# A change to a kernel

A Trainium2 kernel in raw Bass. Each change is traced through the code before it is run; then its result is given, and at the end why.

## The inputs

From the reference program:

~~~python
kernel_name = 'mk_adaln_d2_jaxref_r8_f7e1dc'
~~~

The reference program's inputs, by name, type and shape:

~~~text
L0_attn_hidden_states: float32 [2, 1024, 256]
L0_attn_in_proj_w: float32 [1024, 256]
L0_attn_conv_w: float32 [512, 4]
L0_attn_conv_b: float32 [512]
L0_attn_x_proj_w: float32 [48, 512]
L0_attn_dt_proj_w: float32 [512, 16]
L0_attn_dt_proj_b: float32 [512]
L0_attn_A_log: float32 [512, 16]
L0_attn_D: float32 [512]
L0_attn_out_proj_w: float32 [256, 512]
L0_ffn_router_w: float32 [8, 256]
L0_ffn_gate_w: float32 [8, 688, 256]
L0_ffn_up_w: float32 [8, 688, 256]
L0_ffn_down_w: float32 [8, 256, 688]
L0_c: float32 [2, 256]
L0_wmod: float32 [256, 1536]
L1_attn_Wq: float32 [3, 256, 256]
L1_attn_Wk: float32 [3, 256, 256]
L1_attn_Wv: float32 [3, 256, 256]
L1_attn_fc_w: float32 [256, 256]
L1_attn_fc_b: float32 [256]
L1_ffn_norm1_w: float32 [256]
L1_ffn_norm2_w: float32 [256]
L1_ffn_wq: float32 [256, 2048]
L1_ffn_wk: float32 [256, 512]
L1_ffn_wv: float32 [256, 512]
L1_ffn_wo: float32 [2048, 256]
L1_ffn_gate_w: float32 [256, 8]
L1_ffn_w1: float32 [8, 256, 512]
L1_ffn_w3: float32 [8, 256, 512]
L1_ffn_w2: float32 [8, 512, 256]
L1_c: float32 [2, 256]
L1_wmod: float32 [256, 1536]
~~~

## The kernel

This version passes the check below. Parts that the changes do not touch are left out, as marked.

~~~python
from contextlib import ExitStack, contextmanager
import numpy as np
import concourse.bass as bass
from concourse import mybir
P = 128
F32 = mybir.dt.float32
BF16 = mybir.dt.bfloat16
F32R = mybir.dt.float32r
I32 = mybir.dt.int32
U32 = mybir.dt.uint32
ALU = mybir.AluOpType
ACT = mybir.ActivationFunctionType
AX_X = mybir.AxisListType.X
B, L, D = 2, 1024, 256
NT = B * L // P
TB = L // P
KC = D // P
EPS = 1e-5
DI, NS, DTR, DC = 512, 16, 16, 4
CD = DI // P
EXP = 8
SLOT_TILES = 2 * NT + EXP - 1
AH = 3
H, KV, HD = 16, 4, 128
REP = H // KV
SA, CA, GA, SB, CB, GB = range(6)
class Own:
    def __init__(self, eng, sem):
        self.eng, self.sem, self.base, self.n = eng, sem, 0, 0
    def mark(self, ins):
        ins.then_inc(self.sem, 1)
        self.n += 1
    def wait(self):
        self.eng.wait_ge(self.sem, self.base + self.n)
# ... lines 35 to 38 left out
    def turn(self, i, count, per):
        base, n = self.base, self.n
        self.base, self.n = base + n + i * per, 0
        yield
        assert self.n == per, self.n
        self.base, self.n = base, n + count * per
def ds(i, n=1):
    return bass.ds(i, n)
# ... lines 47 to 49 left out
def flat(ap):
    return ap.rearrange("p a b -> p (a b)")
def dve_rstd(dve, own, src, nrm, g, turn, rms):
    st, mean, var, sd, rstd, t = nrm
# ... lines 54 to 65 left out
    dve.tensor_scalar(var[:, :], var[:, :], EPS, None, ALU.add).then_inc(g.s_var, 1)
    dve.wait_ge(g.s_sd, g.norms + turn)
# ... lines 68 to 72 left out
def act_sqrt(act, nrm, g, turn):
    st, mean, var, sd, rstd, t = nrm
    act.wait_ge(g.s_var, g.norms + turn)
    act.activation(sd[:, :], var[:, :], ACT.Sqrt).then_inc(g.s_sd, 1)
# ... lines 77 to 79 left out
def over(ap, n):
    p, d = ap.shape
    return ap.rearrange("p (a d) -> p a d", a=1).to_broadcast([p, n, d])
def modvec(mod, b, which):
    return mod[:, ds(b), ds(which * D, D)].rearrange("p a d -> p (a d)")
def modulation(nc, g, layer, c_in, wmod, first=None):
    ctx = ExitStack()
    with ctx:
        sb = lambda n, s, d=F32: ctx.enter_context(nc.sbuf_tensor(f"m{layer}_{n}", s, d))
        sem = lambda n: ctx.enter_context(nc.semaphore(f"m{layer}_{n}"))
        cT, sc, w = sb("cT", [P, KC, B]), sb("sc", [P, KC, B]), sb("w", [P, KC, 6 * D])
        sign, size = sb("sign", [P, B, 2, D]), sb("size", [P, B, 2, D])
        s_in, s_silu, s_mm, s_raw = g.mod_sems
        s_own = sem("own")
        LOADED = 16 * (B * KC + 1)
        mod, ps = g.mod, g.ps
        block = ctx.enter_context(nc.Block())
        @block.sync
        def _(sp):
            with nc.allow_non_contiguous_dma(reason="256 values"):
                for b in range(B):
                    for k in range(KC):
                        sp.dma_start(cT[:, k, b:b + 1], c_in[b, k * P:(k + 1) * P].rearrange("(p a) -> p a", a=1)).then_inc(s_in, 16)
            sp.dma_start(w[:, :, :], wmod.rearrange("(k p) n -> p k n", p=P)).then_inc(s_in, 16)
            if first is not None:
                n = first(sp, g.s_io)
                sp.wait_ge(g.s_io, 16 * n)
        if layer == 1:
            @block.gpsimd
            def _(pool):
                for sem_of_layer_0 in g.moe_sems.values():
                    pool.sem_clear(sem_of_layer_0)
        @block.scalar
        def _(act):
            act.wait_ge(s_in, (layer + 1) * LOADED)
            act.activation(sc[:, :, :], cT[:, :, :], ACT.Silu).then_inc(s_silu, 1)
            act_sqrt(act, g.nrm, g, 1)
            for b in range(B):
                act.wait_ge(s_mm, layer * B + b + 1)
                act.activation(mod[:, b, :], ps[:, 4 * b:4 * b + 3, :].rearrange("p a n -> p (a n)"),
                               ACT.Copy).then_inc(s_raw, 1)
        @block.tensor
        def _(pe):
            pe.wait_ge(s_silu, layer + 1)
# ... lines 124 to 130 left out
        def _(dve):
# ... lines 132 to 135 left out
            dve.wait_ge(s_raw, (layer + 1) * B)
# ... lines 137 to 142 left out
            own(dve.tensor_scalar(size[:, :, :, :], size[:, :, :, :], 0.25, None, ALU.max))
            for b in range(B):
                own(dve.scalar_tensor_tensor(v[:, b, 2:6:3, :], sign[:, b, :, :], 1.0, size[:, b, :, :],
                                             ALU.subtract, ALU.mult))
    g.norms += 1
def mamba(nc, g, w_in, conv_w, conv_b, xproj, dtw, dtb, a_log, dskip, w_out):
    ctx = ExitStack()
# ... lines 150 to 410 stand in the diff
    def __call__(self, shape, dtype=F32):
        n = 1
        for s in shape:
            n *= s
        words = n // 2 if dtype == BF16 else n
        v = self.ap[:, self.at:self.at + words]
# ... lines 417 to 431 left out
def moe(nc, g, layer, F, router, gate_w, up_w, down_w, hs=None, norm_w=None, out=None):
    ctx = ExitStack()
    with ctx:
        sb = lambda n, s, d=F32: ctx.enter_context(nc.sbuf_tensor(f"e{layer}_{n}", s, d))
        sem = lambda n: g.moe_sems[n]
        x, mod, ps, ident = g.x, g.mod, g.ps, g.ident
# ... lines 438 to 440 left out
        NF = len(FCH)
        FULL = F // P
        HALF = NF // 2
        S = SLOT_TILES
        W = D + EXP
        RING = 4
# ... lines 447 to 450 left out
        xn = sb("xn", [P, NT, W])
        nrm = norm_buffers(sb, f"e{layer}_n")
# ... lines 453 to 462 left out
        xT, hT = c([2, KC * P]), c([2, NF * P])
# ... lines 464 to 471 left out
        cmpt, idv, id1, pad = c([S, EXP - 1]), c([2, S]), c([S]), c([S])
# ... lines 473 to 490 left out
        res = scr.rearrange("p (a b) -> p a b", a=NT)
        rows = nc.dram_tensor(f"e{layer}_rows", [ROWS + P, W], F32, kind="Internal").ap()
        acc = nc.dram_tensor(f"e{layer}_acc", [ROWS + P, D], F32, kind="Internal").ap()
        s_in, s_acc, s_rows, s_pad = sem("in"), sem("acc"), sem("rows"), sem("pad")
        s_w = [sem(f"w{e}") for e in range(EXP)]
        s_own, s_nrm, s_xn, s_wt = sem("own"), sem("nrm"), sem("xn"), sem("wt")
        s_cols, s_modT, s_res = sem("cols"), sem("modT"), sem("res")
        s_tr, s_xT, s_lg, s_lgT, s_bt = sem("tr"), sem("xT"), sem("lg"), sem("lgT"), sem("bt")
        s_exd, s_ex, s_m, s_rank = sem("exd"), sem("ex"), sem("m"), sem("rank")
        s_oht, s_v0, s_ohs, s_id, s_ids, s_texp = sem("oht"), sem("v0"), sem("ohs"), sem("id"), sem("ids"), sem("texp")
        s_xin = [ctx.enter_context(nc.semaphore(f"e{layer}_xin{r}")) for r in range(RING)]
        s_add = ctx.enter_context(nc.semaphore(f"e{layer}_add"))
        s_xtp, s_xts, s_ws, s_gu, s_sg, s_h = sem("xtp"), sem("xts"), sem("ws"), sem("gu"), sem("sg"), sem("h")
        s_thp, s_hts, s_y, s_ys, s_end = sem("thp"), sem("hts"), sem("y"), sem("ys"), sem("end")
        block = ctx.enter_context(nc.Block())
        NIN = 2 + (norm_w is not None)
        WPER = 16 * (3 + (FULL < NF))
        @block.sync
        def _(sp):
            sp.dma_start(cst[:, :], g.d["moec"]).then_inc(s_in, 16)
            sp.dma_start(rw[:, :, :], router.rearrange("(k p) e -> p k e", p=P)).then_inc(s_in, 16)
            if norm_w is not None:
                sp.dma_start(nwb[:, :], norm_w.rearrange("(a n) -> a n", a=1).to_broadcast([P, D])).then_inc(s_in, 16)
# ... lines 514 to 523 left out
            if hs is None:
                sp.wait_ge(s_xn, 1)
            else:
                sp.wait_ge(s_nrm, NG)
            sp.dma_start(rows[0:ROWS, 0:D].rearrange("(j p) d -> p j d", p=P), xn[:, :, 0:D]).then_inc(s_rows, 16)
            sp.wait_ge(s_wt, 1)
            with nc.allow_non_contiguous_dma(reason="8 weights of a token"):
                sp.dma_start(rows[0:ROWS, D:W].rearrange("(j p) d -> p j d", p=P), xn[:, :, D:W]).then_inc(s_rows, 16)
# ... lines 532 to 544 left out
        def _(pool):
            if hs is not None:
                for b in range(B):
# ... lines 548 to 551 left out
                    ins = pool.tensor_tensor(x[:, v, :], x[:, v, :], res[:, v, :], ALU.add)
# ... lines 553 to 572 left out
        def _(act):
            act_sqrt(act, nrm, g, 1)
            for r in range(NG):
# ... lines 576 to 580 left out
                for k in range(KC):
                    if hs is None:
                        q = (r // (NG // B)) * 2 * KC + k
                        ins = act.activation(xTg[:, r % 2, k, :], ps[:, 2 * (r % 2) + k, :], ACT.Identity,
# ... lines 585 to 625 left out
            def turn(r):
                if r >= 2:
                    pe.wait_ge(s_xT, r - 1)
                pe.wait_ge(s_nrm, r + 1)
                for k in range(KC):
                    for t in range(4):
                        tr = pe.transpose(ps[:, 2 * (r % 2) + k, t * P:(t + 1) * P],
                                          xn[:, 4 * r + t, k * P:(k + 1) * P], ident[:, :])
                tr.then_inc(s_tr, 1)
# ... lines 635 to 853 left out
def attn1(nc, g, wq, wk, wv, fc_w, fc_b):
    ctx = ExitStack()
    with ctx:
        sb = lambda n, s, d=F32: ctx.enter_context(nc.sbuf_tensor(f"a1_{n}", s, d))
        sem = lambda n: ctx.enter_context(nc.semaphore(f"a1_{n}"))
        x, mod, ps, ident = g.x, g.mod, g.ps, g.ident
# ... lines 860 to 862 left out
        nrm = g.nrm
        HI, LO = 0, 1
        THREE = ((HI, HI), (HI, LO), (LO, HI))
        hT = [sb("hT" + half, [P, KC, L], F32R) for half in ("hi", "lo")]
# ... lines 867 to 870 left out
        xn = flat(e[:, :, :]).rearrange("p (a b) -> p a b", a=TB)
        aT = e
        LAG = 2
        RING = LAG + 1
# ... lines 875 to 879 left out
        s_in, s_own, s_xn = sem("in"), sem("own"), sem("xn")
        s_tr, s_hT, s_hl = sem("tr"), sem("hT"), sem("hl")
# ... lines 882 to 886 left out
        s_aT, s_res = sem("aT"), sem("res")
# ... lines 888 to 891 left out
        def pair(i):
            return flat(ps[:, 2 * i:2 * i + 2, :])
# ... lines 894 to 954 left out
            def values(b, h, m):
                at = (b * AH + h) * TB + m
                q = (h * TB + m) % RING
                pe.wait_ge(s_vs, at + 1)
                pe.wait_ge(s_el, at + 1)
                for c in range(KC):
                    for t in range(2):
                        for x_, y_ in THREE:
                            mm = pe.matmul(ps[:, 4 + 2 * c + t, :], vh[x_][:, q, c * P:(c + 1) * P], eh[y_][:, q, t * 512:(t + 1) * 512],
                                           start=(h == 0 and m == 0 and x_ == y_), stop=(h == AH - 1 and m == TB - 1 and x_ == LO))
                mm.then_inc(s_av, 1)
# ... lines 966 to 1099 left out
def attn2(nc, g, hs, norm_w, wq, wk, wv, wo):
    ctx = ExitStack()
    with ctx:
        sb = lambda n, s, d=F32: ctx.enter_context(nc.sbuf_tensor(f"a2_{n}", s, d))
        sem = lambda n: ctx.enter_context(nc.semaphore(f"a2_{n}"))
        x, mod, ps, ident = g.x, g.mod, g.ps, g.ident
        SCALE = 1.0 / float(np.sqrt(HD))
        nrm = norm_buffers(sb, "a2_n")
# ... lines 1108 to 1115 left out
        hT, wh, qT, kT, v, eT = ([
            sb(n + half, shape, F32R) for half in ("hi", "lo")] for n, shape in (
            ("hT", [P, KC, L]), ("wh", [P, KC, WC]), ("qT", [P, REP, L]), ("kT", [P, L]), ("v", [P, TB, HD]), ("eT", [P, 3, REP * P])))
        THREE = ((HI, HI), (HI, LO), (LO, HI))
        e = sb("e", [P, 2, REP, L])
        xn = e[:, 1, 0:2, :].rearrange("p a (b d) -> p (a b) d", d=D)
# ... lines 1122 to 1132 left out
        def pair(i, w=L, p=slice(0, P)):
            return flat(ps[p, 2 * i:2 * i + 2, :])[:, 0:w]
# ... lines 1135 to 1163 left out
        steps = sequence()
# ... lines 1165 to 1174 left out
        bank = {x: (4, 5, 7)[r % 3] for r, x in enumerate(ring)}
# ... lines 1176 to 1238 left out
                        dve.tensor_tensor(eT[LO][:, k % 3, :], ps[:, bank["turn", i, j], :], eT[HI][:, k % 3, :].bitcast(F32),
                                          ALU.subtract).then_inc(s["eTlow"], 1)
# ... lines 1241 to 1363 left out
        def _(pe):
            pe.wait_ge(s["cst"], 1)
            with pe.Fori(0, B) as b:
# ... lines 1367 to 1398 left out
                def body(kv, follows):
# ... lines 1400 to 1402 left out
                    def scores(i, h):
# ... lines 1404 to 1411 left out
                        for t in range(-(-w // 512)):
                            c0, c1 = t * 512, min(w, t * 512 + 512)
                            last = c1 == w
# ... lines 1415 to 1430 left out
                    for what, i, j in steps:
# ... lines 1432 to 1442 left out
                        elif what == "turn":
# ... lines 1444 to 1447 left out
                            for h in range(REP):
                                tr = pe.transpose(ps[:, bank[what, i, j], h * P:(h + 1) * P], e[:, i % 2, h, j * P:(j + 1) * P], ident[:, :])
# ... lines 1450 to 1471 left out
def program(nc, d, out):
    g = Shared()
    ctx = ExitStack()
    with ctx:
        g.x = ctx.enter_context(nc.sbuf_tensor("x", [P, NT, D], F32))
        g.mod = ctx.enter_context(nc.sbuf_tensor("mod", [P, B, 6 * D], F32))
        g.ident = ctx.enter_context(nc.sbuf_tensor("ident", [P, P], F32))
        g.ps = ctx.enter_context(nc.psum_tensor("ps", [P, 8, 512], F32))
        g.s_var, g.s_sd = (ctx.enter_context(nc.semaphore(n)) for n in ("var", "sd"))
        g.s_io = ctx.enter_context(nc.semaphore("io"))
        g.mod_sems = [ctx.enter_context(nc.semaphore(f"mod_{n}")) for n in ("in", "silu", "mm", "raw")]
# ... lines 1483 to 1489 stand in the diff
            return 2
        modulation(nc, g, 0, d["c0"], d["wmod0"], first)
        mamba(nc, g, d["w_in"], d["conv_w"], d["conv_b"], d["xproj"], d["dtw"], d["dtb"], d["a_log"], d["dskip"], d["w_out"])
        moe(nc, g, 0, 688, d["router0"], d["g0"], d["u0"], d["d0"])
        modulation(nc, g, 1, d["c1"], d["wmod1"])
        attn1(nc, g, d["q1"], d["k1"], d["v1"], d["fcw"], d["fcb"])
        hsctx = ExitStack()
        with hsctx:
            hs = hsctx.enter_context(nc.sbuf_tensor("hs", [P, NT, D], F32))
            attn2(nc, g, hs, d["n1"], d["wq"], d["wk"], d["wv"], d["wo"])
            moe(nc, g, 1, 512, d["router1"], d["g1"], d["u1"], d["d1"], hs, d["n2"], out)
def kernel(**inputs):
    import concourse.bacc as _bacc
    from concourse.bass_utils import run_bass_kernel_spmd as _run
    a = {k: np.asarray(v) for k, v in inputs.items()}
# ... lines 1505 to 1517 stand in the diff
    k = np.arange
    row16 = (k(NT) * P).astype(np.float32)
    row16[0] = -1
    wide = lambda v: T(np.broadcast_to(v.reshape(1, -1).astype(np.float32), (P, v.size)))
    freq = np.float32(1.0) / np.power(np.float32(1e6), k(0, HD, 2, dtype=np.float32) / np.float32(HD))
    ang = (k(L, dtype=np.float32)[:, None] * freq[None, :]).T
# ... lines 1524 to 1548 left out
~~~

## The check

Each version is built for the chip and then run in the instruction-level simulator with its race detector on. The run must end, and the outputs must be finite and agree with the reference within bounds. A version can fail by a data race, a semaphore race, a deadlock, NaN or inf, wrong values, a read of memory that it has not written, or a refusal by the build. The simulator fills memory that was never written with NaN and refuses most reads of bytes that still belong to an earlier tile.

## Change 1, to the kernel above

~~~diff
--- before.py
+++ after.py
@@ -150,261 +150,410 @@
     with ctx:
         sb = lambda n, s, d=F32: ctx.enter_context(nc.sbuf_tensor(f"mb_{n}", s, d))
         sem = lambda n: ctx.enter_context(nc.semaphore(f"mb_{n}"))
-        x, mod, ps, ident = g.x, g.mod, g.ps, g.ident
-        win = sb("win", [P, KC, 2 * DI])
-        wx = sb("wx", [P, CD, 2 * NS + DTR])
-        wdt = sb("wdt", [DTR, DI])
-        wout = sb("wout", [P, CD, D])
+        x, mod, ps, ident, nrm = g.x, g.mod, g.ps, g.ident, g.nrm
+        st, mean, var, sd, rstd, t_unused = nrm
+        BK = B * CD
+        NIT = BK * NS
+        bb, dg = sb("bb", [P, NS, L]), sb("dg", [P, NS, L])
+        ud = sb("ud", [P, 2, 2, L])
+        xz, h, dbx, hts = sb("xz", [P, 2, L]), sb("h", [P, 2, L]), sb("dbx", [P, 2, L]), sb("hts", [P, 2, L])
         cw, cb, db, dsk = sb("cw", [P, CD, DC]), sb("cb", [P, CD]), sb("db", [P, CD]), sb("dsk", [P, CD])
         am = sb("am", [P, CD, NS])
-        sel, sel_f = sb("sel", [96, 32], BF16), sb("sel_f", [96, 32])
-        nrm = g.nrm
-        xp = sb("xp", [P, CD, L + DC - 1])
-        z, xa, u = sb("z", [P, CD, L]), sb("xa", [P, CD, L]), sb("u", [P, CD, L])
-        bb = sb("bb", [P, NS, L])
+        ct = sb("ct", [P, B, TB * NS])
         xn = bb[:, 0:2, :].rearrange("p a (t d) -> p (a t) d", d=D)
-        hT = bb[:, 2:4, :]
-        xc = bb[:, 4:8, :]
-        relu_v = bb[:, 4:8, :]
-        abs_v = bb[:, 8:12, :]
-        rest = bb[0:32, 15, :]
-        xdt = sb("xdt", [DTR, L])
-        mid = sb("mid", [32, L], BF16)
-        parts = sb("parts", [96, L], BF16)
-        dbx, h = sb("dbx", [P, 2, L]), sb("h", [P, 2, L])
-        s_in = sem("in")
-        s_own = sem("own")
-        s_sel = sem("sel")
-        s_pad = sem("pad")
-        s_am = sem("am")
-        s_xn = sem("xn")
-        s_tr, s_hT = sem("tr"), sem("hT")
-        s_ip = sem("ip")
-        s_xp, s_z = sem("xp"), sem("z")
-        s_tap, s_conv, s_xa = sem("tap"), sem("conv"), sem("xa")
-        s_xd, s_parts = sem("xd"), sem("parts")
-        s_dt = sem("dt")
-        s_abs, s_exp, s_log, s_u = sem("abs"), sem("exp"), sem("log"), sem("u")
-        s_bps = sem("bps")
-        s_bb = [sem("bb_even"), sem("bb_odd")]
-        HALF = NS // 2
-        s_c, s_da, s_dbx = sem("c"), sem("da"), sem("dbx")
-        s_g, s_y, s_gated = sem("g"), sem("y"), sem("gated")
-        s_op, s_res = sem("op"), sem("res")
+        hT = [bb[:, 2:4, :], bb[:, 4:6, :]]
+        win = bb[:, 6:8, :]
+        xa = [bb[:, 8:12, :], bb[:, 12:16, :]]
+        dtv, abs_v = bb[:, 0:4, :], bb[:, 4:8, :]
+        words = ud[:, :, :, :].rearrange("p a b l -> p (a b l)")
+        XPW = L + DC - 1
+        xp = words[:, 0:2 * XPW].rearrange("p (a l) -> p a l", a=2)
+        wx = words[:, 2 * L + 64:2 * L + 64 + CD * 80].rearrange("p (k n) -> p k n", k=CD)
+        wdt = words[0:DTR, 3 * L:3 * L + DI]
+        xc, zr, ur, dgr = h[:, :, :], xz[:, :, :], dbx[:, :, :], h[:, :, :]
+        xd = [hts[0:80, 0, :], hts[0:80, 1, :]]
+        gt = [[bb[:, k, :] for k in range(CD)], [bb[:, 4 + k, :] for k in range(CD - 1)] + [xz[:, 0, :]]]
+        wout = bb[:, 7, :].rearrange("p (k n) -> p k n", k=CD)
+        tmp = h[:, 0, 0:2 * D].rearrange("p (a d) -> p a d", a=2)
+        dram = lambda n, s: nc.dram_tensor(f"mb_{n}", s, F32, kind="Internal").ap()
+        d_u, d_dt, d_xa, d_z, d_g = (dram(n, [BK, P, L]) for n in ("du", "ddt", "dxa", "dz", "dgat"))
+        d_b, d_dg = dram("db_rows", [B, NS, L]), dram("ddiag", [NS, P, L])
+        s_in, s_win, s_own, s_am, s_pad = sem("in"), sem("win"), sem("own"), sem("am"), sem("pad")
+        s_xn, s_tr, s_ip, s_ev = sem("xn"), sem("tr"), sem("ip"), sem("ev")
+        s_tap, s_conv, s_xa, s_z = sem("tap"), sem("conv"), sem("xa"), sem("z")
+        s_dbl, s_xd, s_ctp, s_ct, s_dg = sem("dbl"), sem("xd"), sem("ctp"), sem("ct"), sem("dg")
+        s_dt, s_abs, s_exp, s_log, s_sp, s_u = sem("dt"), sem("abs"), sem("exp"), sem("log"), sem("sp"), sem("u")
+        s_zout, s_uout = [sem("zout0"), sem("zout1")], [sem("uout0"), sem("uout1")]
+        s_xaout, s_dtout, s_bout = sem("xaout"), [sem("dtout0"), sem("dtout1")], sem("bout")
+        s_dgout = [sem("dgout0"), sem("dgout1")]
+        s_ud, s_xz, s_gout = [sem("ud0"), sem("ud1")], sem("xz"), sem("gout")
+        s_bb, s_dgin = [sem(f"bb{q}") for q in range(NS // 2)], [sem(f"dgin{q}") for q in range(NS // 2)]
+        s_da, s_dbx, s_h, s_tp, s_ht, s_y = sem("da"), sem("dbx"), sem("h"), sem("tp"), sem("ht"), sem("y")
+        s_skip, s_gated, s_gin, s_op, s_res = sem("skip"), sem("gated"), sem("gin"), sem("op"), sem("res")
         block = ctx.enter_context(nc.Block())
         def pair(i):
             return flat(ps[:, 2 * i:2 * i + 2, :])
         @block.sync
         def _(sp):
-            loads = [(win[:, :, :], w_in.rearrange("(k p) n -> p k n", p=P)),
-                     (wx[:, :, :], xproj.rearrange("(k p) n -> p k n", p=P)),
-                     (wdt[:, :], dtw), (wout[:, :, :], w_out.rearrange("(k p) n -> p k n", p=P)),
-                     (cw[:, :, :], conv_w.rearrange("(k p) n -> p k n", p=P)),
-                     (cb[:, :], conv_b), (db[:, :], dtb), (dsk[:, :], dskip),
-                     (am[:, :, :], a_log.rearrange("(k p) n -> p k n", p=P)), (sel_f[:, :], g.sel_dram)]
+            sp.dma_start(win, w_in.rearrange("(k p) n -> p k n", p=P)).then_inc(s_win, 16)
+            loads = [(cw[:, :, :], conv_w.rearrange("(k p) n -> p k n", p=P)), (cb[:, :], conv_b), (db[:, :], dtb),
+                     (dsk[:, :], dskip), (am[:, :, :], a_log.rearrange("(k p) n -> p k n", p=P)),
+                     (wx, xproj.rearrange("(k p) n -> p k n", p=P)), (wdt, dtw)]
             for dst, src in loads:
                 sp.dma_start(dst, src).then_inc(s_in, 16)
-            sp.wait_ge(s_in, 16 * len(loads))
-        LOADED = 160
+            def spill_z(b, k):
+                sp.wait_ge(s_z, 2 * (b * CD + k) + 2)
+                sp.dma_start(d_z[b * CD + k], zr[:, k % 2, :]).then_inc(s_zout[k % 2], 16)
+            def spill_xa(b, k):
+                sp.wait_ge(s_xa, b * CD + k + 1)
+                sp.dma_start(d_xa[b * CD + k], xa[b][:, k, :]).then_inc(s_xaout, 16)
+            for k in range(CD):
+                spill_z(0, k)
+            for k in range(CD):
+                spill_xa(0, k)
+            for k in range(CD):
+                spill_z(1, k)
+            for k in range(CD):
+                spill_xa(1, k)
+            for b in range(B):
+                sp.wait_ge(s_xd, b + 1)
+                sp.dma_start(d_b[b], xd[b][64:80, :]).then_inc(s_bout, 16)
+            for b in range(B):
+                for k in range(CD):
+                    sp.wait_ge(s_sp, b * CD + k + 1)
+                    sp.dma_start(d_dt[b * CD + k], dtv[:, k, :]).then_inc(s_dtout[b], 16)
+                    sp.wait_ge(s_u, b * CD + k + 1)
+                    sp.dma_start(d_u[b * CD + k], ur[:, k % 2, :]).then_inc(s_uout[k % 2], 16)
+            def load_ud(kk):
+                if kk >= 2:
+                    sp.wait_ge(s_dbx, (kk - 1) * NS)
+                    sp.wait_ge(s_da, (kk - 1) * NS)
+                sp.dma_start(ud[:, kk % 2, 0, :], d_u[kk]).then_inc(s_ud[kk % 2], 16)
+                sp.dma_start(ud[:, kk % 2, 1, :], d_dt[kk]).then_inc(s_ud[kk % 2], 16)
+            def load_xz(kk):
+                if kk > 0:
+                    sp.wait_ge(s_gated, kk)
+                    sp.dma_start(d_g[kk - 1], xz[:, 0, :]).then_inc(s_gout, 16)
+                    sp.wait_ge(s_gout, 16 * kk)
+                sp.dma_start(xz[:, 0, :], d_xa[kk]).then_inc(s_xz, 16)
+                sp.dma_start(xz[:, 1, :], d_z[kk]).then_inc(s_xz, 16)
+            def load_rows(b, q):
+                if b > 0:
+                    sp.wait_ge(s_dbx, (b * CD - 1) * NS + 2 * q + 2)
+                with nc.allow_non_contiguous_dma(reason="one row for all partitions"):
+                    sp.dma_start(bb[:, 2 * q:2 * q + 2, :], d_b[b, 2 * q:2 * q + 2, :].rearrange(
+                        "(a n) l -> a n l", a=1).to_broadcast([P, 2, L])).then_inc(s_bb[q], 16)
+            def load_diag(b, q):
+                sp.wait_ge(s_y, (b * CD - 1) * NS + 2 * q + 2)
+                sp.dma_start(dg[:, 2 * q:2 * q + 2, :], d_dg[2 * q:2 * q + 2].rearrange("n p l -> p n l")).then_inc(s_dgin[q], 16)
+            for q in range(2):
+                sp.wait_ge(s_dtout[q], 16 * CD)
+                sp.wait_ge(s_uout[q], 16 * CD)
+                sp.wait_ge(s_zout[q], 16 * CD)
+            sp.wait_ge(s_xaout, 16 * BK)
+            sp.wait_ge(s_bout, 16 * B)
+            load_ud(0)
+            for q in range(NS // 2):
+                load_rows(0, q)
+            load_ud(1)
+            load_xz(0)
+            for q in range(2):
+                sp.wait_ge(s_dgout[q], 16 * NS // 2)
+            for kk in range(1, BK):
+                if kk + 1 < BK:
+                    load_ud(kk + 1)
+                if kk == CD:
+                    for q in range(NS // 2):
+                        load_rows(1, q)
+                        load_diag(1, q)
+                load_xz(kk)
+            last = (BK - 1) * NS
+            sp.wait_ge(s_dbx, last + 8)
+            sp.dma_start(wout, w_out.rearrange("(k p) n -> p k n", p=P)).then_inc(s_gin, 16)
+            for b in range(B):
+                for k in range(CD - b):
+                    sp.dma_start(gt[b][k], d_g[b * CD + k]).then_inc(s_gin, 16)
+            sp.wait_ge(s_gin, 16 * BK)
         @block.vector
         def _(dve):
             own = Own(dve, s_own)
-            for primed in (s_g, s_gated, s_res):
-                dve.sem_inc(primed, 1)
             dve.memset(xp[:, :, 0:DC - 1], 0.0).then_inc(s_pad, 1)
-            with dve.Fori(0, B) as b, own.turn(b, B, TB + 1 + CD * 2 + 4 + CD + CD * (NS + 1) + TB):
-                st, mean, var, sd, rstd, t = nrm
+            def normalised(b):
+                if b > 0:
+                    dve.wait_ge(s_tr, 4 * b)
                 for j in range(TB):
                     c = b * TB + j
-                    own.mark(dve.tensor_scalar(xn[:, j, :], flat(x[:, ds(c), :]), mean[:, ds(c)], rstd[:, ds(c)],
+                    own.mark(dve.tensor_scalar(xn[:, j, :], x[:, c, :], mean[:, c:c + 1], rstd[:, c:c + 1],
                                                ALU.subtract, ALU.mult))
                 own.wait()
-                own(dve.tensor_tensor(xn, xn, over(modvec(mod, b, CA), TB), ALU.mult))
-                dve.tensor_tensor(xn, xn, over(modvec(mod, b, SA), TB), ALU.add).then_inc(s_xn, 1)
+                own(dve.tensor_tensor(xn, xn, over(mod[:, b, CA * D:(CA + 1) * D], TB), ALU.mult))
+                dve.tensor_tensor(xn, xn, over(mod[:, b, SA * D:(SA + 1) * D], TB), ALU.add).then_inc(s_xn, 1)
+            def conv(b):
                 for k in range(CD):
                     dve.wait_ge(s_tap, b * CD + k + 1)
                     for tap in range(DC - 1):
-                        ins = dve.scalar_tensor_tensor(xc[:, k, :], xp[:, k, tap:tap + L], cw[:, k, tap:tap + 1],
-                                                       xc[:, k, :], ALU.mult, ALU.add)
+                        ins = dve.scalar_tensor_tensor(xc[:, k % 2, :], xp[:, k % 2, tap:tap + L], cw[:, k, tap:tap + 1],
+                                                       xc[:, k % 2, :], ALU.mult, ALU.add)
                         if tap < DC - 2:
                             own(ins)
                         else:
                             ins.then_inc(s_conv, 1)
-                dve.wait_ge(s_xd, b + 1)
-                bc = flat(ps[0:32, 0:2, :])
-                own.mark(dve.tensor_copy(xdt[:, :], flat(ps[32:48, 0:2, :])))
-                own(dve.tensor_copy(parts[0:32, :], bc))
-                own(dve.tensor_tensor(rest, bc, parts[0:32, :], ALU.subtract))
-                own(dve.tensor_copy(mid[:, :], rest))
-                dve.tensor_copy(parts[32:64, :], mid[:, :])
-                dve.tensor_tensor(parts[64:96, :], rest, mid[:, :], ALU.subtract).then_inc(s_parts, 1)
+            def split_xd(b):
+                dve.wait_ge(s_dbl, b + 1)
+                dve.tensor_copy(xd[b], flat(ps[0:80, 2 * b:2 * b + 2, :])).then_inc(s_xd, 1)
+            def columns(b):
+                dve.wait_ge(s_ctp, b + 1)
+                dve.tensor_copy(ct[:, b, :], ps[:, 2 * b, 0:TB * NS]).then_inc(s_ct, 1)
+            def steps(b):
                 for k in range(CD):
-                    dve.wait_ge(s_log, b * CD + k + 1)
-                    own(dve.tensor_tensor(xp[:, k, DC - 1:], relu_v[:, k, :], abs_v[:, k, :], ALU.add))
-                    dve.tensor_tensor(u[:, k, :], xp[:, k, DC - 1:], xa[:, k, :], ALU.mult).then_inc(s_u, 1)
-                for n in range(1, NS, 2):
-                    dve.wait_ge(s_bps, b * NS + n + 1)
-                    dve.tensor_copy(bb[:, n, :], pair(n % 4)).then_inc(s_bb[1], 1)
-                with dve.Fori(0, CD) as k, own.turn(k, CD, NS + 1):
-                    for n in range(NS):
-                        at = (b * CD + k) * NS + n
-                        dve.wait_ge(s_da, at + 1)
-                        dve.wait_ge(s_dbx, at + 1)
-                        if n >= 2:
-                            dve.wait_ge(s_y, at - 1)
-                        own.mark(dve.tensor_tensor_scan(h[:, n % 2, :], pair(2 + n % 2), dbx[:, n % 2, :], 0.0,
-                                                        ALU.mult, ALU.add))
-                        own.wait()
-                        for t in range(2):
-                            dve.wait_ge(s_c, 2 * at + t + 1)
-                            ht = h[:, n % 2, t * 512:(t + 1) * 512]
-                            dve.tensor_tensor(ht, ht, ps[:, t, :], ALU.mult).then_inc(s_g, 1)
-                    dve.wait_ge(s_y, (b * CD + k) * NS + NS)
-                    dve.wait_ge(s_z, b * 8 + 8)
-                    xk = flat(xa[:, ds(k), :])
-                    own(dve.scalar_tensor_tensor(xk, xk, dsk[:, ds(k)], pair(1), ALU.mult, ALU.add))
-                    dve.tensor_tensor(xk, xk, flat(z[:, ds(k), :]), ALU.mult).then_inc(s_gated, 1)
-                for j in range(TB):
-                    dve.wait_ge(s_op, b * TB + j + 1)
-                    if j:
-                        dve.wait_ge(s_res, 1 + b * TB + j)
-                    xj = flat(x[:, ds(b * TB + j), :])
-                    own(dve.tensor_tensor(h[:, 0, 0:D], ps[:, j, 0:D], modvec(mod, b, GA), ALU.mult))
-                    dve.tensor_tensor(xj, xj, h[:, 0, 0:D], ALU.add).then_inc(s_res, 1)
-                dve.wait_ge(s_res, 1 + b * TB + TB)
+                    i = b * CD + k
+                    dve.wait_ge(s_log, i + 1)
+                    own(dve.tensor_tensor(dtv[:, k, :], dtv[:, k, :], abs_v[:, k, :], ALU.add))
+                    dve.sem_inc(s_sp, 1)
+                    if i >= 2:
+                        dve.wait_ge(s_uout[k % 2], 16 * (i // 2))
+                    dve.tensor_tensor(ur[:, k % 2, :], dtv[:, k, :], xa[b][:, k, :], ALU.mult).then_inc(s_u, 1)
+            normalised(0)
+            normalised(1)
+            conv(0)
+            conv(1)
+            split_xd(0)
+            split_xd(1)
+            columns(0)
+            steps(0)
+            columns(1)
+            steps(1)
+            def gate(kk):
+                dve.wait_ge(s_y, (kk + 1) * NS)
+                dve.wait_ge(s_xz, 32 * (kk + 1))
+                dve.scalar_tensor_tensor(xz[:, 0, :], xz[:, 0, :], dsk[:, kk % CD:kk % CD + 1], pair(3), ALU.mult,
+                                         ALU.add).then_inc(s_skip, 1)
+                dve.wait_ge(s_skip, kk + 1)
+                dve.tensor_tensor(xz[:, 0, :], xz[:, 0, :], xz[:, 1, :], ALU.mult).then_inc(s_gated, 1)
+            for at in range(NIT):
+                kk, n = at // NS, at % NS
+                dve.wait_ge(s_da, at + 1)
+                dve.wait_ge(s_dbx, at + 1)
+                if at >= 2:
+                    dve.wait_ge(s_tp, 2 * (at - 1))
+                dve.tensor_tensor_scan(h[:, at % 2, :], pair(at % 2), dbx[:, at % 2, :], 0.0, ALU.mult, ALU.add).then_inc(s_h, 1)
+                if n == 1 and kk > 0:
+                    gate(kk - 1)
+            gate(BK - 1)
+            dve.wait_ge(s_tp, 2 * NIT)
+            for j in range(NT):
+                dve.wait_ge(s_op, j + 1)
+                if j >= 2:
+                    dve.wait_ge(s_res, j - 1)
+                own(dve.tensor_tensor(tmp[:, j % 2, :], ps[:, j % 8, 0:D], mod[:, j // TB, GA * D:(GA + 1) * D], ALU.mult))
+                dve.tensor_tensor(x[:, j, :], x[:, j, :], tmp[:, j % 2, :], ALU.add).then_inc(s_res, 1)
         @block.scalar
         def _(act):
-            act.wait_ge(s_in, LOADED)
-            act.activation(sel[:, :], sel_f[:, :], ACT.Copy).then_inc(s_sel, 1)
+            act.wait_ge(s_in, 16 * 7)
             act.activation(am[:, :, :], am[:, :, :], ACT.Exp).then_inc(s_am, 1)
             act.wait_ge(s_am, 1)
             act.activation(am[:, :, :], am[:, :, :], ACT.Copy, scale=-1.0).then_inc(s_am, 1)
-            act.wait_ge(s_am, 2)
             act.wait_ge(s_pad, 1)
-            with act.Fori(0, B) as b:
+            def rows_of(b):
                 for q in range(4):
-                    act.wait_ge(s_tr, b * 4 + q + 1)
-                    act.activation(hT[:, q // 2, (q % 2) * 512:(q % 2) * 512 + 512], ps[:, q, :], ACT.Copy).then_inc(s_hT, 1)
+                    act.wait_ge(s_tr, 4 * b + q + 1)
+                    act.activation(hT[b][:, q // 2, (q % 2) * 512:(q % 2) * 512 + 512], ps[:, (b * 20 + q) % 8, :],
+                                   ACT.Copy).then_inc(s_ev, 1)
+            def activated(b, k):
+                act.wait_ge(s_conv, b * CD + k + 1)
+                act.activation(xa[b][:, k, :], xc[:, k % 2, :], ACT.Silu).then_inc(s_xa, 1)
+            def projected(b):
                 for e in range(16):
+                    bank = (b * 20 + 4 + e) % 8
                     act.wait_ge(s_ip, b * 16 + e + 1)
                     c, t = e // 2, e % 2
                     if c < CD:
-                        act.activation(xp[:, c, DC - 1 + t * 512:DC - 1 + (t + 1) * 512], ps[:, e % 8, :],
-                                       ACT.Copy).then_inc(s_xp, 1)
+                        if t == 0 and b * CD + c >= 2:
+                            act.wait_ge(s_conv, b * CD + c - 1)
+                        act.activation(xp[:, c % 2, DC - 1 + t * 512:DC - 1 + (t + 1) * 512], ps[:, bank, :], ACT.Copy).then_inc(s_ev, 1)
+                        if t == 1:
+                            if b * CD + c >= 2:
+                                act.wait_ge(s_xa, b * CD + c - 1)
+                            act.wait_ge(s_ev, b * 20 + 4 + e + 1)
+                            act.activation(xc[:, c % 2, :], xp[:, c % 2, DC - 1:], ACT.Identity, bias=cb[:, c:c + 1],
+                                           scale=cw[:, c, DC - 1:DC]).then_inc(s_tap, 1)
+                            if c >= 1:
+                                activated(b, c - 1)
                     else:
-                        act.activation(z[:, c - CD, t * 512:(t + 1) * 512], ps[:, e % 8, :], ACT.Silu).then_inc(s_z, 1)
-                    if c < CD and t:
-                        act.wait_ge(s_xp, b * 8 + e + 1)
-                        act.activation(xc[:, c, :], xp[:, c, DC - 1:], ACT.Identity, bias=cb[:, c:c + 1],
-                                       scale=cw[:, c, DC - 1:DC]).then_inc(s_tap, 1)
-                for k in range(CD):
-                    act.wait_ge(s_conv, b * CD + k + 1)
-                    act.activation(xa[:, k, :], xc[:, k, :], ACT.Silu).then_inc(s_xa, 1)
+                        k = c - CD
+                        if e == 2 * CD:
+                            activated(b, CD - 1)
+                        if t == 0 and b * CD + k >= 2:
+                            act.wait_ge(s_zout[k % 2], 16 * ((b * CD + k) // 2))
+                        act.activation(zr[:, k % 2, t * 512:(t + 1) * 512], ps[:, bank, :], ACT.Silu).then_inc(s_ev, 1)
+                        act.wait_ge(s_ev, b * 20 + 4 + e + 1)
+                        act.sem_inc(s_z, 1)
+            rows_of(0)
+            projected(0)
+            rows_of(1)
+            projected(1)
+            act.wait_ge(s_xd, B)
+            for b in range(B):
+                if b > 0:
+                    act.wait_ge(s_dtout[b - 1], 16 * CD)
                 for k in range(CD):
                     act.wait_ge(s_dt, b * CD + k + 1)
-                    act.activation(relu_v[:, k, :], pair(1 + k % 2), ACT.Relu, bias=db[:, k:k + 1])
-                    act.activation(abs_v[:, k, :], pair(1 + k % 2), ACT.Abs, bias=db[:, k:k + 1]).then_inc(s_abs, 1)
+                    if b > 0:
+                        act.wait_ge(s_u, (b - 1) * CD + k + 1)
+                    act.activation(dtv[:, k, :], pair(2 + k % 2), ACT.Relu, bias=db[:, k:k + 1])
+                    if b > 0:
+                        act.wait_ge(s_sp, (b - 1) * CD + k + 1)
+                    act.activation(abs_v[:, k, :], pair(2 + k % 2), ACT.Abs, bias=db[:, k:k + 1]).then_inc(s_abs, 1)
                 for k in range(CD):
                     act.wait_ge(s_abs, b * CD + k + 1)
                     act.activation(abs_v[:, k, :], abs_v[:, k, :], ACT.Exp, scale=-1.0).then_inc(s_exp, 1)
                 for k in range(CD):
                     act.wait_ge(s_exp, b * CD + k + 1)
                     act.activation(abs_v[:, k, :], abs_v[:, k, :], ACT.Ln, bias=1.0).then_inc(s_log, 1)
-                act.wait_ge(s_u, b * CD + CD)
-                for n in range(0, NS, 2):
-                    act.wait_ge(s_bps, b * NS + n + 1)
-                    act.activation(bb[:, n, :], pair(n % 4), ACT.Copy).then_inc(s_bb[0], 1)
-                for half in s_bb:
-                    act.wait_ge(half, (b + 1) * HALF)
-                with act.Fori(0, CD) as k:
-                    act.wait_ge(s_gated, 1 + b * CD + k)
-                    for n in range(NS):
-                        at = (b * CD + k) * NS + n
-                        if n >= 2:
-                            act.wait_ge(s_g, 1 + 2 * (at - 1))
-                        act.activation(pair(2 + n % 2), flat(xp[:, ds(k), DC - 1:]), ACT.Exp,
-                                       scale=flat(am[:, ds(k), n:n + 1])).then_inc(s_da, 1)
+            act.wait_ge(s_am, 2)
+            act.wait_ge(s_ctp, B)
+            act.wait_ge(s_ct, B)
+            def decay(at):
+                kk, n = at // NS, at % NS
+                if n == 0:
+                    act.wait_ge(s_ud[kk % 2], 32 * (kk // 2 + 1))
+                if at >= 2:
+                    act.wait_ge(s_h, at - 1)
+                act.activation(pair(at % 2), ud[:, kk % 2, 1, :], ACT.Exp, scale=am[:, kk % CD, n:n + 1]).then_inc(s_da, 1)
+            decay(0)
+            decay(1)
+            for at in range(NIT):
+                for half in range(2):
+                    act.wait_ge(s_tp, 2 * at + half + 1)
+                    if at >= 2:
+                        act.wait_ge(s_y, at - 1)
+                    act.activation(hts[:, at % 2, half * 512:(half + 1) * 512], ps[:, 4 + half, :], ACT.Copy).then_inc(s_ht, 1)
+                if at + 2 < NIT:
+                    decay(at + 2)
         @block.gpsimd
         def _(pool):
-            with pool.Fori(0, B) as b:
-                for k in range(CD):
-                    pool.wait_ge(s_gated, 1 + b * CD + k)
-                    for n in range(NS):
-                        at = (b * CD + k) * NS + n
-                        pool.wait_ge(s_bb[n % 2], b * HALF + n // 2 + 1)
-                        if n >= 2:
-                            pool.wait_ge(s_g, 1 + 2 * (at - 1))
-                        pool.tensor_tensor(dbx[:, n % 2, :], u[:, k, :], bb[:, n, :], ALU.mult).then_inc(s_dbx, 1)
+            def diagonals(b, n, dst):
+                for q in range(TB):
+                    ins = pool.tensor_scalar(dst[:, q * P:(q + 1) * P], ident[:, :], ct[:, b, q * NS + n:q * NS + n + 1], 1.0,
+                                             ALU.mult, ALU.mult)
+                ins.then_inc(s_dg, 1)
+            pool.wait_ge(s_ct, 1)
+            for n in range(NS):
+                diagonals(0, n, dg[:, n, :])
+            pool.wait_ge(s_ct, 2)
+            pool.wait_ge(s_xa, BK)
+            for n in range(NS):
+                if n >= 2:
+                    pool.wait_ge(s_dgout[n % 2], 16 * (n // 2))
+                diagonals(1, n, dgr[:, n % 2, :])
+                pool.wait_ge(s_dg, NS + n + 1)
+                pool.dma_start(d_dg[n], dgr[:, n % 2, :]).then_inc(s_dgout[n % 2], 16)
+            for q in range(2):
+                pool.wait_ge(s_uout[q], 16 * CD)
+            for at in range(NIT):
+                kk, n = at // NS, at % NS
+                if n == 0:
+                    pool.wait_ge(s_ud[kk % 2], 32 * (kk // 2 + 1))
+                if kk % CD == 0 and n % 2 == 0:
+                    pool.wait_ge(s_bb[n // 2], 16 * (kk // CD + 1))
+                if at >= 2:
+                    pool.wait_ge(s_h, at - 1)
+                pool.tensor_tensor(dbx[:, at % 2, :], ud[:, kk % 2, 0, :], bb[:, n, :], ALU.mult).then_inc(s_dbx, 1)
         @block.tensor
         def _(pe):
-            pe.wait_ge(s_in, LOADED)
-            pe.wait_ge(s_sel, 1)
-            with pe.Fori(0, B) as b:
+            def turned(b):
                 pe.wait_ge(s_xn, b + 1)
-                pe.wait_ge(s_res, 1 + b * TB)
                 for q in range(4):
+                    ticket = b * 20 + q
+                    if ticket >= 8:
+                        pe.wait_ge(s_ev, ticket - 7)
                     for j in range(4):
-                        tr = pe.transpose(ps[:, q, j * P:(j + 1) * P],
+                        tr = pe.transpose(ps[:, ticket % 8, j * P:(j + 1) * P],
                                           xn[:, 4 * (q % 2) + j, (q // 2) * P:(q // 2 + 1) * P], ident[:, :])
                     tr.then_inc(s_tr, 1)
-                pe.wait_ge(s_hT, b * 4 + 4)
+            def projected(b):
+                pe.wait_ge(s_win, 16)
+                pe.wait_ge(s_ev, b * 20 + 4)
                 for e in range(16):
-                    if e >= 8:
-                        pe.wait_ge(s_xp, b * 8 + e - 7)
+                    ticket = b * 20 + 4 + e
+                    if ticket >= 8:
+                        pe.wait_ge(s_ev, ticket - 7)
                     c, t = e // 2, e % 2
                     for k in range(KC):
-                        mm = pe.matmul(ps[:, e % 8, :], win[:, k, c * P:(c + 1) * P], hT[:, k, t * 512:(t + 1) * 512],
+                        mm = pe.matmul(ps[:, ticket % 8, :], win[:, k, c * P:(c + 1) * P], hT[b][:, k, t * 512:(t + 1) * 512],
                                        start=(k == 0), stop=(k == KC - 1))
                     mm.then_inc(s_ip, 1)
-                pe.wait_ge(s_z, b * 8 + 8)
+            def narrow(b):
                 for k in range(CD):
                     pe.wait_ge(s_xa, b * CD + k + 1)
                     for t in range(2):
-                        mm = pe.matmul(ps[0:48, t, :], wx[:, k, :], xa[:, k, t * 512:(t + 1) * 512],
+                        mm = pe.matmul(ps[0:80, 2 * b + t, :], wx[:, k, :], xa[b][:, k, t * 512:(t + 1) * 512],
                                        start=(k == 0), stop=(k == CD - 1))
-                mm.then_inc(s_xd, 1)
-                pe.wait_ge(s_parts, b + 1)
+                mm.then_inc(s_dbl, 1)
+            def columns(b):
+                pe.wait_ge(s_xd, b + 1)
+                for q in range(TB):
+                    tr = pe.transpose(ps[:, 2 * b, q * NS:(q + 1) * NS], xd[b][32:48, q * P:(q + 1) * P], ident[32:48, 32:48])
+                tr.then_inc(s_ctp, 1)
+            def steps(b):
                 for k in range(CD):
-                    if k >= 2:
+                    if b * CD + k >= 2:
                         pe.wait_ge(s_abs, b * CD + k - 1)
                     for t in range(2):
-                        mm = pe.matmul(ps[:, 2 + 2 * (k % 2) + t, :], wdt[:, k * P:(k + 1) * P],
-                                       xdt[:, t * 512:(t + 1) * 512], start=True, stop=True)
+                        mm = pe.matmul(ps[:, 4 + 2 * (k % 2) + t, :], wdt[:, k * P:(k + 1) * P],
+                                       xd[b][0:DTR, t * 512:(t + 1) * 512], start=True, stop=True)
                     mm.then_inc(s_dt, 1)
-                pe.wait_ge(s_abs, b * CD + CD)
-                for n in range(NS):
-                    if n >= 4:
-                        pe.wait_ge(s_bb[n % 2], b * HALF + n // 2 - 1)
-                    for t in range(2):
-                        mm = pe.matmul(ps[:, 2 * (n % 4) + t, :], sel[:, n:n + 1].to_broadcast([96, P]),
-                                       parts[:, t * 512:(t + 1) * 512], start=True, stop=True)
-                    mm.then_inc(s_bps, 1)
-                with pe.Fori(0, CD) as k:
-                    for half in s_bb:
-                        pe.wait_ge(half, (b + 1) * HALF)
-                    def c_row(n, t, at):
-                        pe.wait_ge(s_g, 1 + 2 * at + (t + 1 if n else 0))
-                        pe.matmul(ps[:, t, :], sel[:, NS + n:NS + n + 1].to_broadcast([96, P]),
-                                  parts[:, t * 512:(t + 1) * 512], start=True, stop=True).then_inc(s_c, 1)
-                    for t in range(2):
-                        c_row(0, t, (b * CD + k) * NS)
-                    pe.wait_ge(s_gated, 1 + b * CD + k)
-                    for n in range(NS):
-                        at = (b * CD + k) * NS + n
-                        for t in range(2):
-                            if n + 1 < NS:
-                                c_row(n + 1, t, at)
-                            else:
-                                pe.wait_ge(s_g, 1 + 2 * at + t + 1)
-                            mm = pe.matmul(ps[:, 2 + t, :], ident[:, :], h[:, n % 2, t * 512:(t + 1) * 512],
-                                           start=(n == 0), stop=(n == NS - 1))
-                        mm.then_inc(s_y, 1)
-                pe.wait_ge(s_gated, 1 + b * CD + CD)
-                for j in range(TB):
-                    for k in range(CD):
-                        mm = pe.matmul(ps[:, j, 0:D], xa[:, k, j * P:(j + 1) * P], wout[:, k, :],
-                                       start=(k == 0), stop=(k == CD - 1))
-                    mm.then_inc(s_op, 1)
+            turned(0)
+            projected(0)
+            turned(1)
+            projected(1)
+            pe.wait_ge(s_in, 16 * 7)
+            pe.wait_ge(s_ev, 40)
+            for b in range(B):
+                narrow(b)
+            for b in range(B):
+                columns(b)
+                steps(b)
+            pe.wait_ge(s_abs, BK)
+            def turn_state(at):
+                pe.wait_ge(s_h, at + 1)
+                for half in range(2):
+                    if at >= 1:
+                        pe.wait_ge(s_ht, 2 * (at - 1) + half + 1)
+                    for q in range(4):
+                        c = (4 * half + q) * P
+                        tr = pe.transpose(ps[:, 4 + half, q * P:(q + 1) * P], h[:, at % 2, c:c + P], ident[:, :])
+                    tr.then_inc(s_tp, 1)
+            def sum_state(at):
+                kk, n = at // NS, at % NS
+                if n == 0 and kk > 0:
+                    pe.wait_ge(s_skip, kk)
+                if kk == 0 and n == 0:
+                    pe.wait_ge(s_dg, NS)
+                if kk == CD and n % 2 == 0:
+                    pe.wait_ge(s_dgin[n // 2], 16)
+                for half in range(2):
+                    pe.wait_ge(s_ht, 2 * at + half + 1)
+                    for q in range(4):
+                        c = (4 * half + q) * P
+                        mm = pe.matmul(ps[:, 6 + half, q * P:(q + 1) * P], hts[:, at % 2, c:c + P], dg[:, n, c:c + P],
+                                       start=(n == 0 and q == 0), stop=(n == NS - 1), skip_group_check=True)
+                mm.then_inc(s_y, 1)
+            for at in range(NIT):
+                turn_state(at)
+                if at > 0:
+                    sum_state(at - 1)
+            sum_state(NIT - 1)
+            pe.wait_ge(s_gin, 16 * BK)
+            pe.wait_ge(s_gated, BK)
+            for j in range(NT):
+                if j >= 8:
+                    pe.wait_ge(s_res, j - 7)
+                b = j // TB
+                for k in range(CD):
+                    mm = pe.matmul(ps[:, j % 8, 0:D], gt[b][k][:, (j % TB) * P:(j % TB + 1) * P], wout[:, k, :],
+                                   start=(k == 0), stop=(k == CD - 1))
+                mm.then_inc(s_op, 1)
 class Carve:
     def __init__(self, ap):
         self.ap, self.at = ap, 0
@@ -1483,7 +1632,7 @@
         g.moe_sems = {n: ctx.enter_context(nc.semaphore(f"moe_{n}")) for n in MOE_SEMS}
         g.norms = 0
         g.nrm = norm_buffers(lambda n, s: ctx.enter_context(nc.sbuf_tensor(n, s, F32)), "n")
-        g.sel_dram, g.d = d["sel"], d
+        g.d = d
         def first(sp, s):
             sp.dma_start(g.x[:, :, :], d["hidden"].rearrange("(j p) d -> p j d", p=P)).then_inc(s, 16)
             sp.dma_start(g.ident[:, :], d["ident"]).then_inc(s, 16)
@@ -1505,13 +1654,13 @@
     T = np.ascontiguousarray
     chunked = lambda v: T(v.reshape(CD, P).T)
     xp = a["L0_attn_x_proj_w"]
+    pad16 = np.zeros((16, DI), np.float32)
     host = {
         "hidden": T(a["L0_attn_hidden_states"].reshape(B * L, D)),
         "ident": np.eye(P, dtype=np.float32),
-        "sel": np.tile(np.eye(32, dtype=np.float32), (3, 1)),
         "c0": T(a["L0_c"]), "wmod0": T(a["L0_wmod"]), "c1": T(a["L1_c"]), "wmod1": T(a["L1_wmod"]),
         "w_in": T(a["L0_attn_in_proj_w"].T), "conv_w": T(a["L0_attn_conv_w"]), "conv_b": chunked(a["L0_attn_conv_b"]),
-        "xproj": T(np.concatenate([xp[DTR:], xp[:DTR]], 0).T), "dtw": T(a["L0_attn_dt_proj_w"].T),
+        "xproj": T(np.concatenate([xp[:DTR], pad16, xp[DTR + NS:], pad16, xp[DTR:DTR + NS]], 0).T), "dtw": T(a["L0_attn_dt_proj_w"].T),
         "dtb": chunked(a["L0_attn_dt_proj_b"]), "a_log": T(a["L0_attn_A_log"]), "dskip": chunked(a["L0_attn_D"]),
         "w_out": T(a["L0_attn_out_proj_w"].T),
     }
~~~

### Trace

1. Hunks in order.
   - mamba buffers: `bb` and `dg` [P,16,1024], `ud`, `xz`, `h`, `dbx`, `hts`, `ct`. Views `xn`, `hT`, `win`, `xa`, `dtv`, `abs_v` sit in `bb`; `xp`, `wx`, `wdt` in `ud`; `xc`, `dgr`, `tmp` in `h`; `ur` in `dbx`; `xd` in `hts`. DRAM spills and about 65 semaphores are added.
   - sync: spills, reloads, diagonals, gated output.
   - vector: normalise, convolution, steps, scans, gates.
   - scalar: ticketed evacuation, decay, `hts` copies.
   - gpsimd: diagonals, spill of `dgr`, `dbx` products.
   - tensor: tickets over 8 banks, state transposes (banks 4, 5), sums (banks 6, 7).
   - program and host: `sel` goes, `xproj` becomes 80 columns.

2. Space, in bytes per partition. `bb` + `dg` take 131072, `ud` 16384, and the four [2,L] buffers 32768, making 180224. With `x` 16384, `mod` 12288, `ident` 512 and `ct` 1024 the sum is 210432. Small weights add 368, giving 210800. Against the limit of about 208 KiB, about 2,000 remain for the norm buffers. Their shapes are in left-out lines; a few [P,16] arrays and a statistics array would fit. The total cannot be closed exactly.

3. Views. `xp` takes 2*1027 = 2054 words, `wx` starts at 2112 and ends at 2432, and `wdt` spans 3072 to 3584. They are disjoint inside 4096. The host order dt(16), pad, C(16), pad, B(16) puts dt at partitions 0, C at 32 and B at 64, which matches `xd[b][0:DTR]`, `[32:48]` and `[64:80]`. The C transpose uses `ident[32:48, 32:48]`, on the same rows. All these starts are quadrant starts.

4. Does `s_in` match? Seven loads give 112, and ACT and PE wait for `16 * 7`. `win` has its own `s_win`.

5. Tickets. Per batch, 4 transposes + 16 projections = 20 `s_ev` increments. PE ticket 8 waits for 1 and ticket 20 (bank 4) waits for 13, which frees ticket 12, also bank 4. `pe.wait_ge(s_ev, 40)` precedes `narrow`. The banks are evacuated before reuse.

6. Convolution ring. For i=2, ACT waits `s_conv` 1 before writing `xp` slot 0, and `s_xa` 1 before `xc` slot 0. DVE reaches `conv(0)` only after `normalised(1)`, which needs `s_tr` 4, and PE gives that before `projected(0)`. No cycle. For the z ring, i=4 waits `s_zout[0]` 32, meaning spills 0 and 2; each waits on ACT data that itself waited for the previous DMA, so the increments do not mix.

7. Steps. For batch 1 ACT waits `s_dtout[0]` 64, `s_u` k+1 and `s_sp` k+1 before it overwrites `dtv` and `abs_v`. `ur` slot k%2 waits `s_uout[k%2]` for the earlier spill. Banks 4 to 7 are guarded by `s_abs`.

8. Does the first reload destroy live weights? `load_ud(0)` follows waits on `s_dtout`, `s_uout`, `s_zout`, `s_xaout` and `s_bout`. The complete `s_uout` implies all step matmuls (`wdt`), `narrow` (`wx`) and the convolution (`xp`) are done. `bb` rows are free too, and `xd` has been spilled by `s_bout`. Those overlays are ordered.

9. Who last used `h` before scan 0? `dgr` is `h[:, :, :]`. Pool runs `if n >= 2: pool.wait_ge(s_dgout[n % 2], 16 * (n // 2))`, writes the slot, waits `s_dg`, then issues `pool.dma_start(d_dg[n], dgr[:, n % 2, :])`. At n=2 it waits dgout[0] 16, for DMA 0. At n=14 it waits dgout[0] 112, for DMA 12. At n=15 it waits dgout[1] 112, for DMA 13. DMAs 14 and 15 reach 128 on their semaphores, and Pool never waits for 128.

10. What stands between those two reads and the scan's writes? Pool next waits `s_uout`, then `s_ud[0]` 32 and `s_bb[0]` 16, and issues `dbx` 0. On sync, `load_ud(0)`, all `load_rows(0, q)`, `load_ud(1)` and `load_xz(0)` come before `sp.wait_ge(s_dgout[q], 16 * NS // 2)`. So neither `s_ud` nor `s_bb` carries the 128. ACT's `decay(0)` needs `s_ct`, `s_ctp`, `s_am` and `s_ud[0]`, again with no `s_dgout`.

11. DVE at=0 waits `s_da` 1 and `s_dbx` 1, and `at >= 2` is false. It then writes `h[:, 0, :]` while DMA 14 may still be reading it. At=1 writes `h[:, 1, :]`, the source of DMA 15, after `s_da` 2 and `s_dbx` 2 only. Could Pool's program order help? It orders only the issue of the DMA; the Trainium skill's DMA page makes the full completion semaphore the sign that a transfer is done. A half-megabyte transfer has about 2 µs of fixed cost besides the move, and the first product follows its issue directly when Pool is the late engine. The accesses are unordered in the dependency graph whatever the timing.

12. Main loop for a deadlock. At kk=4 sync waits `s_dbx` and `s_da` 64, then alternates rows and diagonals. The last diagonal pair needs `s_y` 64, so `sum_state(63)`, which follows `turn_state(64)`. That needs scan 64, whose `s_bb[0]` 32 and `s_ud[0]` 96 are already supplied by `load_rows(1, 0)` and `load_ud(4)`. `gate(3)` sits after scan 65 and needs `s_y` 64 and `s_xz` 128, loaded at kk=3. `sum_state(64)` waits `s_skip` 4 and `s_dgin[0]` 16. The loop proceeds.

13. State ring. `hts` slot at%2 waits `s_y` at-1. Banks 4 and 5 wait for the previous `s_ht`. `h` waits `s_tp` 2*(at-1). A sum bank has `start` only at n=0, q=0, so later column blocks overwrite on clear bits and then accumulate. `s_gin` reaches 8*16 = 128 with 1+4+3 loads, and `bb` rows 0 to 7 are free at `s_dbx` 120.

14. Weighing: the early phase, ring counts and values hold, and the space margin looks narrow but sufficient. The certain omission is that spills 14 and 15 of `dgr` have no completion wait on any path to scans 0 and 1. The forecast is that the race detector reports a DMA read of `h` against the DVE scan's write.

Verdict before the run: it fails with a data race (chance of passing: 12 in 100).

### Result

The version failed with a data race.

~~~text
RaceCondition: Single-core race (core 0)
WRITE(mb_h) without proper synchronization with prior op READ(mb_h) that updates mb_dgout0 to 128, but this WRITE only waited on mb_dgout0 >= 112. The prior op is SDMA packets on SWDGE queue 0 (qPoolDynamic) engines 0,1,2,3,4,5,6,7,8,9,10,11,12,13,14,15 (#14 on engine 0).
Prior Instruction I-2679 :  PL DMACopy wait:S[mb_dg]>=31 out=[dt.float32@mb_ddiag_set+1835008:[[1024, 128], [1, 1024]]] in=[dt.float32@mb_h_set:[[2048, 128], [1, 1024]]] queue=qPoolDynamic mode=Copy oob_is_err=True cce_op=AluOpType.bypass single_packet=False ant_dge_precooked=False  update:S[mb_dgout0]+=16
Current Instruction I-493 : DVE TensorScalarPtr wait:S[mb_dbx]>=1 out=[dt.float32@mb_h_set:[[2048, 128], [1, 1024]]] in=[dt.float32@ps_set:[[4096, 128], [1, 1024]], 0, dt.float32@mb_dbx_set:[[2048, 128], [1, 1024]]] op0=AluOpType.mult reverse0=False op1=AluOpType.add reverse1=False apply_transpose=False is_tensor_scalar_addr=False is_scalar_tensor_tensor=True is_tensor_tensor_scan=True negate_second_output=False  update:S[mb_h]++1
~~~

## Trying a fix

Steps 9 to 11 found this fault. `mb_dgout0` updated to 128 belongs to spill 14 of `dgr`; the 112 is Pool's last ring wait, reached by scan 0 through `mb_dbx` >= 1. `mb_dgout1` lacks its 128 before scan 1 likewise.

~~~diff
--- before.py
+++ after.py
@@ -451,4 +451,5 @@
             for q in range(2):
                 pool.wait_ge(s_uout[q], 16 * CD)
+                pool.wait_ge(s_dgout[q], 16 * NS // 2)
             for at in range(NIT):
                 kk, n = at // NS, at % NS
~~~

Pool waits for 128 on both `s_dgout` semaphores before its first product, so `s_dbx` carries both completions to scans 0 and 1. Eight spills per semaphore supply exactly 128, and they need nothing from the main loop, so no cycle arises. No space is added. The other overlays trace as ordered, but values and the PSUM sums past scan 0 have not been run, which leaves some risk. Chance of passing: 77 in 100.

The patched version stopped with an error in the simulator.

~~~text
RuntimeError: Attempt to update semaphore #216 a2_v but uncleared and last updated by mb_op
~~~

### A second try, on top of the first

The run no longer shows the first race: the patch cured it, and a second fault that it hid now shows. The message says that `a2_v` updates semaphore 216, still uncleared, whose last update was by `mb_op`. Recounted, `mamba` took 32 semaphores before the change and takes 65 after it, 33 more. A NeuronCore has 256, of which some are reserved, and those of a finished phase return without being cleared, so a later phase, `attn2`, likely runs out of fresh ones and draws a used one. The repair here clears them while `mamba` still holds them, after every engine has left its block. A callback entered before `nc.Block()` runs just there. `m0_own` is released even earlier and would likely be drawn too, so `modulation` gets the same clearing. The printed `pool.sem_clear` for layer 1 is the pattern.

~~~diff
--- before.py
+++ after.py
@@ -83,4 +83,12 @@
 def modvec(mod, b, which):
     return mod[:, ds(b), ds(which * D, D)].rearrange("p a d -> p (a d)")
+def wipe(nc, ctx, sems):
+    def tail():
+        with nc.Block() as block:
+            @block.gpsimd
+            def _(pool):
+                for s in sems:
+                    pool.sem_clear(s)
+    ctx.callback(tail)
 def modulation(nc, g, layer, c_in, wmod, first=None):
     ctx = ExitStack()
@@ -94,4 +102,5 @@
         LOADED = 16 * (B * KC + 1)
         mod, ps = g.mod, g.ps
+        wipe(nc, ctx, [s_own])
         block = ctx.enter_context(nc.Block())
         @block.sync
@@ -150,5 +159,6 @@
     with ctx:
         sb = lambda n, s, d=F32: ctx.enter_context(nc.sbuf_tensor(f"mb_{n}", s, d))
-        sem = lambda n: ctx.enter_context(nc.semaphore(f"mb_{n}"))
+        made = []
+        sem = lambda n: made.append(ctx.enter_context(nc.semaphore(f"mb_{n}"))) or made[-1]
         x, mod, ps, ident, nrm = g.x, g.mod, g.ps, g.ident, g.nrm
         st, mean, var, sd, rstd, t_unused = nrm
@@ -191,4 +201,5 @@
         s_da, s_dbx, s_h, s_tp, s_ht, s_y = sem("da"), sem("dbx"), sem("h"), sem("tp"), sem("ht"), sem("y")
         s_skip, s_gated, s_gin, s_op, s_res = sem("skip"), sem("gated"), sem("gin"), sem("op"), sem("res")
+        wipe(nc, ctx, made)
         block = ctx.enter_context(nc.Block())
         def pair(i):
~~~

All 65 `mb_` semaphores and each `own` of `modulation` are zero before release, after their DMA counts have been waited for. At most 33 more are drawn than before, so the reuse should stay within the cleared ones if the oldest are reused first. The risks are that order, the extra block holding only Pool work, and values that no message has yet confirmed. Space is unchanged. Chance of passing: 72 in 100.

The patched version passed the check.

The pass confirms that both patches together clear the race and the error over the reused semaphore in the simulator; it was not run on a chip. Which old semaphores are drawn rests on left-out lines, and the `m0_own` clearing was never tested alone. Both faults are cured. The price is an extra block after `mamba` and after each `modulation`, with Pool's clears there. `s_xin`, `s_add` and the `a1_` semaphores still have no printed clear, should reuse reach them.

## Why change 1 failed

The Trainium skill's DMA page gives the first rule: only the full completion count shows that a transfer is done. Before the change no DMA read `h`, so the scans had no spill to wait for. A chip is exposed too: an overtaken read would store scan state as batch 1 diagonals for n=14 or 15. How often the timing permits it was not run.

The second rule is that a semaphore keeps its count when its name is released. The next phase to draw it counts from zero, so a wait for at least a count could pass at once on the old total. It has to be cleared after its last update and its last wait, with every engine past both, and before its next use. Before the change `mamba` took 33 fewer, and the kernel passed without such clears; that fresh semaphores then sufficed is likely, but rests on left-out lines.

The trace in hindsight. Steps 9 to 11 decided the first fault, and they hold. The second was outside the trace: step 1 noted "about 65 semaphores" and asked neither how many the program has nor whether released ones are cleared.

Step 2 left open whether the norm buffers, whose shapes are left out, fit in about 2,000 bytes; the program reached the simulator, so that doubt is settled. The patched version leaves the early overlays, the main loop and the `hts` ring of steps 5 to 8, 12 and 13 as they were, so its pass supports them under the simulator.

To carry over. When a ring used for DMA spills is a view of a buffer that a later phase writes, check that the full counts of the last DMA on each slot reach the new writer; the waits inside the ring loop stop one transfer short per slot. When a change adds semaphores, also count them over the whole program and check that each one is cleared before a later phase that draws it again updates it or waits on it.
